# Gated pair units, two attention stages and routed experts on 1024 tokens

A Trainium2 kernel in raw Bass, and a series of changes to it. Each change is traced through the code, then its result is given.

The kernel builds one list of steps, `PLAN`, and every engine that walks it does so in the same order, running its own branch for each step. A tensor-engine step gets a number from `NUMBER`, uses PSUM bank number modulo 8, and counts up `pe_filled`; the engine that empties the bank counts up that bank's `bank_read`. `filled`, `was_read` and `fill` turn these counts into waits, so a bank is refilled only after its earlier content was read. The 1024 tokens are handled as two halves of 512, whose steps are interleaved in `PLAN`. Inputs and constants arrive by DMA, each behind a semaphore such as `d_const`, `d_low` or `d_b`.

## The inputs

The reference program's inputs, by name, type and shape:

~~~text
x: float32 [32, 32, 128]
cond_64: float32 [32, 64]
mask_BxS_bf1: bool [32, 32]
L0_cond_wt: float32 [8, 128]
L0_cond_wg: float32 [8, 64]
L0_cond_w_gate: float32 [8, 128, 64]
L0_cond_w_up: float32 [8, 128, 64]
L0_cond_w_down: float32 [8, 64, 128]
L0_cond_sw_gate: float32 [128, 128]
L0_cond_sw_up: float32 [128, 128]
L0_cond_sw_down: float32 [128, 128]
L0_attn_w_qkv: float32 [128, 384]
L0_attn_w_proj: float32 [128, 128]
L0_attn_b_proj: float32 [128]
L0_cond2_g_norm: float32 [128]
L0_cond2_Wq: float32 [128, 1024]
L0_cond2_Wkv: float32 [128, 128]
L0_cond2_q_scale: float32 [64]
L0_cond2_k_scale: float32 [64]
L0_cond2_null_attn_bias: float32 [16]
L0_cond2_w0: float32 [1, 128]
L0_cond2_b0: float32 [128]
L0_cond2_g0: float32 [128]
L0_cond2_w1: float32 [128, 128]
L0_cond2_b1: float32 [128]
L0_cond2_g1: float32 [128]
L0_cond2_w2: float32 [128, 16]
L0_cond2_b2: float32 [16]
L0_cond2_Wout: float32 [1024, 128]
L0_cond2_g_out: float32 [128]
L0_ffn_norm_w: float32 [128]
L0_ffn_router_w: float32 [128, 8]
L0_ffn_w1: float32 [8, 128, 256]
L0_ffn_w3: float32 [8, 128, 256]
L0_ffn_w2: float32 [8, 256, 128]
~~~

## The kernel

This version passes the check below. Parts that the changes do not touch are left out, as marked.

~~~python
from contextlib import ExitStack
import numpy as np
import concourse.bass as bass
from concourse import mybir
F32 = mybir.dt.float32
F32R = mybir.dt.float32r
U8 = mybir.dt.uint8
ALU = mybir.AluOpType
ACT = mybir.ActivationFunctionType
AX_X = mybir.AxisListType.X
P = 128
SEQ = 32
NSEQ = 32
D = 128
TOK = SEQ * NSEQ
HALF = 512
NH = TOK // HALF
TILES = TOK // P
TPH = HALF // P
SPT = P // SEQ
SPH = HALF // SEQ
E = 8
M = 64
PAIRS = E // 2
UNITS = PAIRS + 1
G = 64
F = 256
FC = F // P
LOOPS = 2
AH, AD = 16, 8
AG = 4
CH, CD = 16, 64
HP = CH // 2
KEYS = SEQ + 1
KC = 2 * KEYS
HC = 4 * KC
BANKS = 8
SM_COLS = HP * KC
NEG = -1.0e30
COLS = ["g_norm", "norm_w", "q_scale", "k_scale", "null_k"]
ROWS = [("b_proj", D), ("g_out", D), ("null_bias", CH), ("w0", D), ("b0", D), ("g0", D),
        ("b1", D), ("g1", D), ("b2", CH)]
def offsets(parts):
    at, out = 0, {}
    for name, width in parts:
        out[name] = (at, at + width)
        at += width
    return out, at
CONST_AT, CONST_W = offsets([
# ... lines 50 to 52 left out
WIDE_CONSTS = CONST_AT["position"][0]
PACK_A_AT, PACK_A_W = offsets([
    ("wt", E), ("s_gate", P), ("s_up", P), ("gate", PAIRS * P), ("up", PAIRS * P), ("down", PAIRS * D),
    ("s_down", D)])
PACK_B_AT, PACK_B_W = offsets([
    ("wqkv", 3 * D), ("wproj", D), ("cols", len(COLS)), ("wk", CD), ("wv", CD), ("router", E),
    ("rel_w1", D), ("rel_w2", CH)])
PACK_C_AT, PACK_C_W = offsets([("cond", NSEQ), ("wg", E)])
ROW_AT, ROW_W = offsets(ROWS)
def constants():
    c = np.zeros((P, CONST_W), np.float32)
    p = np.arange(P)
    def put(name, a):
        lo, hi = CONST_AT[name]
        c[:a.shape[0], lo:hi] = a.reshape(a.shape[0], hi - lo)
# ... lines 68 to 83 left out
    put("rank", np.tile(np.arange(E, 0, -1.0), (P, 1)))
# ... lines 85 to 87 left out
def make_plan():
    def a_units(h):
        for u in (PAIRS, *range(PAIRS)):
            yield from (("ga", h, u), ("ua", h, u))
    def attention_b(h, after):
        if after is None:
            return [st for t in range(TPH) for st in
                    [("bs", h, t), ("bv", h, t)] + [("bn", h, t - 1)] * (t > 0)] + [("bn", h, TPH - 1)]
        second = b_second(after)
        out = []
        for t in range(TPH + 2):
            out += second[t]
            out += [("bv", h, t - 1)] * (1 <= t <= TPH) + [("bs", h, t)] * (t < TPH)
            out += [("bn", h, t - 1)] * (1 <= t <= TPH)
        return out + [st for part in second[TPH + 2:] for st in part]
    def b_second(h):
        out = []
        for t in range(TPH + 2):
            part = []
            if t < TPH:
                part.append(("bt", h, t))
            if 0 <= t - 1 < TPH:
                part.append(("bp", h, t - 1))
            if 0 <= t - 2 < TPH:
                part.append(("bo", h, t - 2))
            out.append(part)
        return out + [[("ln", h)]]
    def c_first(h):
        yield from (("ln2", h), ("xn", h), ("ck", h))
        for hp in range(HP):
            yield ("cq", h, hp)
        yield from (("ck2", h), ("kT", h), ("ss", h))
        for t in range(TPH):
            yield ("cv", h, t)
        yield ("s2", h)
    def c_second(h):
        out = []
        for t in range(TPH + 5):
            part = []
            if t < TPH:
                part += [("bm", h, t), ("cs", h, t, 0), ("cs", h, t, 1), ("ca", h, t)]
            if 0 <= t - 1 < TPH:
                part += [("cm", h, t - 1)]
            if 0 <= t - 2 < TPH:
                part += [("cn", h, t - 2)]
            if 0 <= t - 3 < TPH:
                part += [("ct", h, t - 3, 0), ("ct", h, t - 3, 1)]
            if 0 <= t - 4 < TPH:
                part += [("cp", h, t - 4, 0), ("cp", h, t - 4, 1)]
            if 0 <= t - 5 < TPH:
                part += [("co", h, t - 5)]
            out.append(part)
        return out
    def prepare(l, h):
        return [("fn", l, h), ("fm", l, h), ("fT", l, h), ("fr", l, h), ("fw", l, h)]
    def experts(l, h):
        out = []
        for e in range(E + 1):
            if e < E:
                for f in range(FC):
                    out += [("g", l, h, e, f), ("u", l, h, e, f)]
            if e:
                out += [("y", l, h, e - 1)]
        return out
    def flat(parts):
        return [st for part in parts for st in part]
    def merge(a, b):
        at = sorted([((i + 0.5) / len(a), 0, i) for i in range(len(a))] +
                    [((i + 0.5) / len(b), 1, i) for i in range(len(b))])
        return [(a, b)[which][i] for _, which, i in at]
    units = [list(a_units(h)) for h in range(NH)]
    plan = [("xT", 0), ("lg", 0), ("xT", 1), ("lg", 1), ("w", 0), *units[0], ("w", 1), ("wT", 0)]
    plan += [("wB", 0, u) for u in range(PAIRS)]
    plan += [*units[1][:4], ("yT", 0), *units[1][4:], ("wT", 1)]
    plan += [("wB", 1, u) for u in range(PAIRS)]
    plan += [("bq", 0), ("bk", 0), ("yT", 1), *attention_b(0, None)]
    rel = [("rel1",), ("split_q", 0), ("relT1",), ("relM1",), ("split_q", 1), ("null",), ("relT2",),
           ("split", 0), ("relM2",), ("split", 1), ("bias", 0), ("split", 2), ("bias", 1)]
    plan += merge([("bq", 1), ("bk", 1), *attention_b(1, 0)], rel)
    splits = [("split", e) for e in range(3, E)]
    rest = flat(b_second(1))
    ahead = 7
    plan += merge([("ln2", 0), *rest[:ahead], ("xn", 0), ("ck", 0), *rest[ahead:]], splits)
    first = [list(c_first(h)) for h in range(NH)]
    second = [c_second(h) for h in range(NH)]
    plan += first[0][3:]
    plan += flat(second[0][:TPH])
    plan += merge(flat(second[0][TPH:]), first[1][:-TPH - 1])
    plan += merge(first[1][-TPH - 1:], prepare(0, 0))
    body = experts(0, 0)
    cut = len(body) * 5 // 8
    plan += merge(body[:cut], flat(second[1])) + merge(body[cut:], prepare(0, 1))
    for (l, h), after in (((0, 1), (1, 0)), ((1, 0), (1, 1)), ((1, 1), None)):
        body = experts(l, h)
        cut = len(body) // 2
        plan += body[:cut] + (merge(body[cut:], prepare(*after)) if after else body[cut:])
        if l == LOOPS - 1:
            plan.append(("out", h))
    return plan
PE_STEPS = {"xT", "lg", "ga", "ua", "wT", "wB", "yT", "relT1", "relM1", "relT2", "relM2", "bias", "null",
            "bq", "bk", "bv", "bs", "bt", "bp", "bo", "xn", "ck", "kT", "cv", "cq", "ss", "s2", "cs", "ct",
            "cp", "co", "fT", "fr", "g", "u", "y"}
PLAN = make_plan()
NUMBER = {s: n for n, s in enumerate(s for s in PLAN if s[0] in PE_STEPS)}
def layer_kernel(nc, x, pack_a, pack_b, pack_c, rows, null_v, key_mask, w_q, w_out, w13, w2, consts, out):
    with ExitStack() as ctx:
        def sb(name, shape, dt=F32):
            return ctx.enter_context(nc.sbuf_tensor(name, shape, dt))
        def sem(name):
            return ctx.enter_context(nc.semaphore(name))
        bank = [ctx.enter_context(nc.psum_tensor(f"bank{i}", [P, 512], F32)) for i in range(BANKS)]
        c_sb = sb("c_sb", [P, CONST_W])
        a_sb = sb("a_sb", [P, PACK_A_W])
        b_sb = sb("b_sb", [P, PACK_B_W])
        g_sb = sb("g_sb", [G, PACK_C_W])
        r_sb = sb("r_sb", [P, ROW_W])
        def const(name, parts=P):
            return c_sb[0:parts, CONST_AT[name][0]:CONST_AT[name][1]]
        def pack_a_at(name):
            return a_sb[:, PACK_A_AT[name][0]:PACK_A_AT[name][1]]
        def pack_b_at(name):
            return b_sb[:, PACK_B_AT[name][0]:PACK_B_AT[name][1]]
        def row(name, parts=P):
            return r_sb[0:parts, ROW_AT[name][0]:ROW_AT[name][1]]
        def column(name):
            n = PACK_B_AT["cols"][0] + COLS.index(name)
            return b_sb[:, n:n + 1]
        ident = const("ident")
        wt, wqkv, wproj = pack_a_at("wt"), pack_b_at("wqkv"), pack_b_at("wproj")
        gate = pack_a_at("gate").rearrange("p (u m) -> p u m", u=PAIRS)
        up = pack_a_at("up").rearrange("p (u m) -> p u m", u=PAIRS)
        down = pack_a_at("down").rearrange("p (u n) -> p u n", u=PAIRS)
        sel_r = sb("sel_r", [16, PAIRS * P], F32R)
        wqh = sb("wqh", [P, HP * P], F32R)
        wql = sb("wql", [P, HP * P], F32R)
# ... lines 223 to 232 left out
        SIL, HR = 4, 6
# ... lines 234 to 237 left out
        qg = big[:, 0:AG * HALF].rearrange("p (g t) -> p g t", g=AG)
        kj = big[:, AG * HALF:].rearrange("p (b j k) -> p b j k", b=SPH, j=4)
        qT = big[:, :].rearrange("p (c t) -> p c t", c=HP)
        sq = sb("sq", [P, 4, HALF])
        ssT = sb("ssT", [P, HALF])
        SMR = 5
# ... lines 244 to 256 left out
        def small(*shape):
            n = int(np.prod(shape))
            a = tiny[:, used[0]:used[0] + n]
            used[0] += n
            if len(shape) == 2:
                return a.rearrange("p (a b) -> p a b", a=shape[0])
            return a
# ... lines 264 to 310 left out
        def tokens_of(v, pairs=HP):
            return v.rearrange("p (c n) -> p c n", c=pairs)[:, :, 0:2 * SEQ].rearrange("p c (a k) -> p c a k", a=2)
        def nulls_of(v, pairs=HP):
            return v.rearrange("p (c n) -> p c n", c=pairs)[:, :, 2 * SEQ:KC]
        def over_keys(v, pairs=HP):
            return v.rearrange("p (c a) -> p c a", a=2).unsqueeze(3).broadcast_to([P, pairs, 2, SEQ])
        def bank_of(step):
            return bank[NUMBER[step] % BANKS]
        def filled(eng, step):
            eng.wait_ge(pe_filled, NUMBER[step] + 1)
        def read_out(ins, step):
            ins.then_inc(bank_read[NUMBER[step] % BANKS], 1)
        def was_read(eng, step):
            n = NUMBER[step]
            eng.wait_ge(bank_read[n % BANKS], n // BANKS + 1)
        def order(kind):
            return {st[1:]: n + 1 for n, st in enumerate(st for st in PLAN if st[0] == kind)}
# ... lines 328 to 332 left out
        def sm_slot(kind, h, t):
            return soft_n[(kind, h, t)] % SMR
        def sm_user_before(kind, h, t):
            n = soft_n[(kind, h, t)] - SMR
            if n < 0:
                return None
            k, hh, tt = soft[n]
            return ("bt", hh, tt) if k == "bs" else ("ct", hh, tt, 1)
        block = ctx.enter_context(nc.Block())
        @block.sync
        def _(sp):
# ... lines 344 to 350 left out
            sp.dma_start(b_sb[:], pack_b).then_inc(d_b, 16)
            sp.dma_start(c_sb[0:SEQ, WIDE_CONSTS:], consts[0:SEQ, WIDE_CONSTS:]).then_inc(d_low, 16)
            for b in range(SPT):
                src = key_mask.rearrange("(t b) k -> b t k", b=SPT)[b:b + 1].broadcast_to([SEQ, TILES, SEQ])
# ... lines 355 to 378 left out
        def split_load(eng, e):
            slot = (e + 2) % 4
            if slot < 2:
                eng.wait_ge(d_13[slot], 16 * (e // 4 + 1))
            else:
                eng.wait_ge(d_13[slot], 16 * (e // 4 + 1))
            return sq[:, slot, :]
        @block.tensor
        def _(pe):
            def fill(step):
                n = NUMBER[step]
                if n >= BANKS:
                    pe.wait_ge(bank_read[n % BANKS], n // BANKS)
                return bank[n % BANKS]
            def done(mm):
                mm.then_inc(pe_filled, 1)
            def three_pass(o, wh, wl, h):
                pe.matmul(o, wh, nTh[:, h, :], start=True, stop=False)
                pe.matmul(o, wl, nTh[:, h, :], start=False, stop=False)
                return pe.matmul(o, wh, nTl[:, h, :], start=False, stop=True)
            pe.wait_ge(d_const, 16)
            for st in PLAN:
# ... lines 401 to 430 left out
                elif kind == "wB":
                    h, u = a
                    pe.wait_ge(s["consts_r"], 1)
                    was_read(pe, ("wT", h))
                    mm = pe.matmul(o[:], sel_r[:, u * P:(u + 1) * P], wTr[:, h, :], start=True, stop=True)
                elif kind == "yT":
                    h, = a
                    for i in range(PAIRS):
                        was_read(pe, ("wB", h, i))
                    pe.matmul(o[:], pack_a_at("s_down"), hT[:, PAIRS, :], start=True, stop=False)
                    for u in range(PAIRS):
                        mm = pe.matmul(o[:], down[:, u, :], hT[:, u, :], start=False, stop=(u == PAIRS - 1))
                elif kind in ("relT1", "relT2"):
                    pe.wait_ge(s["rel_silu"], 1 if kind == "relT1" else 2)
                    mm = pe.transpose(o[:, 0:SEQ], rel[:, :], ident[0:SEQ, 0:SEQ])
                elif kind == "relM1":
                    pe.wait_ge(d_b, 16)
                    was_read(pe, ("relT1",))
                    mm = pe.matmul(o[0:SEQ, 0:D], relT[:, :], pack_b_at("rel_w1"), start=True, stop=True)
                elif kind == "relM2":
                    was_read(pe, ("relT2",))
                    mm = pe.matmul(o[0:SEQ, 0:CH], relT[:, :], pack_b_at("rel_w2"), start=True, stop=True)
                elif kind == "bias":
                    was_read(pe, ("relM2",))
                    pe.wait_ge(d_low, 16)
                    for k in range(a[0] * 16, a[0] * 16 + 16):
                        shift = const("toeplitz", SEQ)[:, 31 - k:63 - k]
                        for b in range(SPT):
                            mm = pe.matmul(o[b * SEQ:(b + 1) * SEQ, (k % 16) * CH:(k % 16 + 1) * CH], shift,
                                           rel_h[0:SEQ, :], start=True, stop=True)
                elif kind == "null":
                    pe.wait_ge(s["null_sq"], 1)
                    mm = pe.matmul(o[:, 0:1], const("ones_h2"), nk[:, 0:1], start=True, stop=True)
                elif kind in ("bq", "bk"):
                    h, = a
                    was_read(pe, ("yT", h))
                    pe.wait_ge(d_b, 16)
                    w = wqkv[:, 0:D] if kind == "bq" else wqkv[:, D:2 * D]
                    mm = pe.matmul(o[:], w, xyT[:, h, :], start=True, stop=True)
                elif kind == "bv":
                    h, t = a
                    for b in range(SPT):
                        y_b = xyT[:, h, t * P + b * SEQ:t * P + (b + 1) * SEQ]
                        for j in range(4):
                            w = wqkv[:, 2 * D:].rearrange("p (g j d) -> p g j d", g=AG, j=4)[:, :, j, :]
                            mm = pe.matmul(o[32 * j:32 * j + 32, b * SEQ:(b + 1) * SEQ], y_b, w,
                                           start=True, stop=True)
                elif kind == "bs":
                    h, t = a
                    was_read(pe, ("bq", h))
                    was_read(pe, ("bk", h))
                    for g in range(AG):
                        for b in range(SPT):
                            q0 = t * P + b * SEQ
                            mm = pe.matmul(o[b * SEQ:(b + 1) * SEQ, g * P:(g + 1) * P], qg[:, g, q0:q0 + SEQ],
                                           kj[:, t * SPT + b, :, :], start=True, stop=True)
                elif kind == "bt":
                    h, t = a
                    pe.wait_ge(s["p_norm"], h * TPH + t + 1)
                    src = sm[:, sm_slot("bs", h, t), :]
                    for g in range(AG):
                        mm = pe.transpose(o[:, g * P:(g + 1) * P], src[:, g * P:(g + 1) * P], ident)
# ... lines 493 to 503 left out
                elif kind == "bo":
                    h, t = a
                    was_read(pe, ("bp", h, t))
                    mm = pe.matmul(o[:, 0:D], oB[:, t % 2, :], wproj, start=True, stop=True)
                elif kind == "xn":
                    h, = a
                    pe.wait_ge(s["xn"], h + 1)
                    for t in range(TPH):
                        mm = pe.transpose(o[:, t * P:(t + 1) * P], z[:, h * TPH + t, :], ident)
                elif kind == "ck":
                    h, = a
                    was_read(pe, ("xn", h))
                    for t in range(TPH):
                        mm = pe.matmul(o[:, t * CD:(t + 1) * CD], nT[:, h, t * P:(t + 1) * P], pack_b_at("wk"),
# ... lines 518 to 531 left out
                elif kind == "cq":
                    h, hp = a
                    pe.wait_ge(s["n_lo"], n_order[("xn", h)])
                    pe.wait_ge(s["wq_lo"], hp // 4 + 1)
                    mm = three_pass(o[:], wqh[:, hp * P:(hp + 1) * P], wql[:, hp * P:(hp + 1) * P], h)
# ... lines 537 to 617 left out
        def _(act):
            def copy(o, i, **k):
                return act.activation(o, i, ACT.Copy, **k)
            act.wait_ge(d_const, 16)
            for st in PLAN:
                kind, a = st[0], st[1:]
                if kind == "xT":
                    filled(act, st)
                    read_out(copy(xyT[:, a[0], :], bank_of(st)[:]), st)
                elif kind == "lg":
                    h, = a
                    was_read(act, st)
                    act.activation(rt_p[h], rt_p[h], ACT.Exp, scale=0.5).then_inc(s["rt_exp"], 1)
                elif kind == "ga":
                    filled(act, st)
                    n = ga_order[a]
                    if n > SIL:
                        was_read(act, ("ua", *ga_list[n - SIL - 1]))
                    read_out(copy(sil[:, (n - 1) % SIL, :], bank_of(st)[:]), st)
                elif kind == "wT":
                    filled(act, st)
                    read_out(copy(wTr[:, a[0], :], bank_of(st)[0:2 * E, :]), st)
                elif kind == "yT":
                    filled(act, st)
                    read_out(copy(xyT[:, a[0], :], bank_of(st)[:]), st)
                elif kind in ("rel1", "relM1"):
                    act.wait_ge(s["rel_silu_in"], 1 if kind == "rel1" else 2)
                    act.activation(rel[:, :], rel[:, :], ACT.Silu).then_inc(s["rel_silu"], 1)
                elif kind in ("relT1", "relT2"):
                    filled(act, st)
                    read_out(copy(relT[:, :], bank_of(st)[:, 0:SEQ]), st)
                elif kind == "bq":
                    h, = a
                    filled(act, st)
                    if h:
                        filled(act, ("bs", h - 1, TPH - 1))
                    for g in range(AG):
                        ins = copy(qg[:, g, :], bank_of(st)[:], scale=const("mask_g")[:, g:g + 1])
                    read_out(ins, st)
                elif kind == "bs":
                    h, t = a
                    was_read(act, st)
                    v = sm[:, sm_slot("bs", h, t), 0:HALF]
                    act.activation(v, v, ACT.Exp).then_inc(s["b_exp"], 1)
                elif kind == "bt":
                    h, t = a
                    filled(act, st)
                    n = h * TPH + t
                    if n >= 2:
                        filled(act, ("bp", (n - 2) // TPH, (n - 2) % TPH))
                    read_out(copy(pT[:, t % 2, 0:HALF], bank_of(st)[:]), st)
                elif kind == "bp":
                    h, t = a
                    filled(act, st)
                    n = h * TPH + t
                    if n >= 2:
                        filled(act, ("bo", (n - 2) // TPH, (n - 2) % TPH))
                    read_out(copy(oB[:, t % 2, :], bank_of(st)[:, 0:P]), st)
                elif kind == "xn":
                    filled(act, st)
                    read_out(copy(nT[:, a[0], :], bank_of(st)[:], scale=column("g_norm")), st)
                elif kind == "kT":
                    h, = a
# ... lines 681 to 685 left out
                    for h2 in range(2):
                        r = slice(64 * h2, 64 * h2 + 64)
                        src = bank_of(st)[r, :].rearrange("p (b k) -> p b k", b=SPH)
                        dst = kTb[r, :, h2 * SEQ:(h2 + 1) * SEQ]
                        ins = copy(dst, src, scale=kscale8[r, :])
                    read_out(ins, st)
                elif kind == "cq":
                    h, hp = a
# ... lines 694 to 696 left out
                    else:
                        filled(act, ("bs", NH - 1, TPH - 1))
                    read_out(copy(qT[:, hp, :], bank_of(st)[:]), st)
                elif kind == "s2":
                    h, = a
# ... lines 702 to 708 left out
                elif kind == "ct":
# ... lines 710 to 714 left out
                    else:
                        filled(act, ("bp", NH - 1, TPH - 2 + n))
                    read_out(copy(pT[0:KC, t % 2, c * HALF:(c + 1) * HALF], bank_of(st)[0:KC, :]), st)
                elif kind == "fT":
                    filled(act, st)
# ... lines 720 to 731 left out
        def _(pool):
            n_chain = [0]
            def link(ins):
                n_chain[0] += 1
                ins.then_inc(pool_chain, 1)
                pool.wait_ge(pool_chain, n_chain[0])
            power = const("power")
            pool.memset(kTb[:, :, :], 0.0).then_inc(s["zero"], 1)
            pool.wait_ge(d_const, 16)
            for st in PLAN:
                kind, a = st[0], st[1:]
                if kind == "lg":
# ... lines 744 to 747 left out
                    c = g_sb[:, h * SPH:(h + 1) * SPH].unsqueeze(2).broadcast_to([G, SPH, SEQ])
                    pool.tensor_copy(cond_x.rearrange("g (b t) -> g b t", b=SPH), c).then_inc(s["cond"], 1)
                elif kind == "w":
                    h, = a
# ... lines 752 to 832 left out
        def _(dve):
            n_chain = [0]
            def link(ins):
                n_chain[0] += 1
                ins.then_inc(dve_chain, 1)
                dve.wait_ge(dve_chain, n_chain[0])
            def route_start(st, h):
                filled(dve, st)
                lv = bank_of(st)[:, 0:TPH * E].rearrange("p (t e) -> p t e", t=TPH)
                link(dve.tensor_reduce(rt_max, lv, AX_X, ALU.max))
                ins = dve.tensor_tensor(rt_p[h], lv, rt_max.unsqueeze(2).broadcast_to([P, TPH, E]), ALU.subtract)
                read_out(ins, st)
            def over(v):
                return v.unsqueeze(2).broadcast_to([P, TPH, E])
            def route_finish(h, count, eps):
                p, w = rt_p[h], rt_w[h]
                rank = const("rank").unsqueeze(1).broadcast_to([P, TPH, E])
                dve.wait_ge(s["rt_exp"], count)
                link(dve.tensor_reduce(rt_s, p, AX_X, ALU.add))
                link(dve.reciprocal(rt_s, rt_s))
                link(dve.tensor_tensor(p, p, over(rt_s), ALU.mult))
                def best(src, taken):
                    link(dve.tensor_reduce(rt_s, src, AX_X, ALU.max))
                    link(dve.tensor_tensor(rt_a, src, over(rt_s), ALU.is_equal))
                    link(dve.tensor_tensor(rt_a, rt_a, rank, ALU.mult))
                    link(dve.tensor_reduce(rt_s, rt_a, AX_X, ALU.max))
                    link(dve.tensor_tensor(taken, rt_a, over(rt_s), ALU.is_equal))
# ... lines 860 to 864 left out
                link(dve.tensor_reduce(rt_s, rt_b, AX_X, ALU.add))
                link(dve.tensor_scalar(rt_s, rt_s, eps, None, ALU.add))
                link(dve.reciprocal(rt_s, rt_s))
                link(dve.tensor_tensor(w, rt_b, over(rt_s), ALU.mult))
            def rel_norm(src, gain, add, n):
                r = rel[:, :]
                if add is not None:
                    link(dve.tensor_tensor(r, src, row(add, SEQ), ALU.add))
                link(dve.bn_stats(rel_s[0:SEQ, 0:6], r))
                link(dve.bn_aggr(rel_s[0:SEQ, 6:8], rel_s[0:SEQ, 0:6]))
                dve.tensor_scalar(rel_s[0:SEQ, 8:9], rel_s[0:SEQ, 7:8], 1e-5, None, ALU.add).then_inc(s["relvar"], 1)
                dve.wait_ge(s["relr"], n)
                link(dve.tensor_scalar(r, r, rel_s[0:SEQ, 6:7], rel_s[0:SEQ, 9:10], ALU.subtract, ALU.mult))
                dve.tensor_tensor(r, r, row(gain, SEQ), ALU.mult).then_inc(s["rel_silu_in"], 1)
            def split_n(st, h):
                was_read(dve, st)
                dve.tensor_copy(nTh[:, h, :], nT[:, h, :]).then_inc(s["n_hi"], 1)
                dve.wait_ge(s["n_hi"], n_order[st])
                dve.tensor_tensor(nTl[:, h, :], nT[:, h, :], nTh[:, h, :].bitcast(F32),
                                  ALU.subtract).then_inc(s["n_lo"], 1)
            def z_norm(h, t):
                i = h * TPH + t
                dve.wait_ge(s["zr"], i + 1)
                link(dve.tensor_scalar(z[:, i, :], z[:, i, :], zmv[:, i, 0:1], zr[:, i:i + 1], ALU.subtract,
                                       ALU.mult))
                dve.tensor_tensor(z[:, i, :], z[:, i, :], row("g_out"), ALU.mult).then_inc(s["z"], 1)
            def square(h, hp):
                n = h * HP + hp
                was_read(dve, ("cq", h, hp))
                if hp >= 4:
                    dve.wait_ge(s["ssmm"], h * (HP - 1) + hp - 3)
                elif h:
                    filled(dve, ("ss", h - 1))
                else:
                    dve.wait_ge(s["w13_lo"], E)
                v = qT[:, hp, :]
                dve.tensor_tensor(sq[:, hp % 4, :], v, v, ALU.mult).then_inc(s["sq"], 1)
            dve.wait_ge(d_const, 16)
            for st in PLAN:
                kind, a = st[0], st[1:]
                if kind == "lg":
                    route_start(st, a[0])
                    if a[0] == 1:
                        dve.wait_ge(d_low, 16)
                        dve.tensor_copy(sel_r[:, :], const("select", 16)).then_inc(s["consts_r"], 1)
                elif kind == "w":
                    h, = a
                    route_finish(h, h + 1, 1e-20)
                    link(dve.tensor_copy(rt_hi[:, :, :], rt_w[h]))
                    dve.tensor_copy(wpk[h][:, :, 0:E], rt_hi[:, :, :].bitcast(F32))
                    dve.tensor_tensor(wpk[h][:, :, E:], rt_w[h], rt_hi[:, :, :].bitcast(F32),
                                      ALU.subtract).then_inc(s["wpk"], 1)
                elif kind == "ua":
                    h, u = a
                    n = ga_order[a]
                    was_read(dve, ("ga", h, u))
                    v = sil[:, (n - 1) % SIL, :]
                    dve.scalar_tensor_tensor(v, v, 0.01, v, ALU.mult, ALU.max).then_inc(s["leaky"], 1)
                    filled(dve, st)
                    if h:
                        filled(dve, ("yT", h - 1))
                    dve.wait_ge(s["leaky"], n)
                    read_out(dve.tensor_tensor(hT[:, u, :], v, bank_of(st)[:], ALU.mult), st)
# ... lines 928 to 932 left out
                elif kind == "rel1":
                    dve.wait_ge(d_row, 16)
                    dve.wait_ge(d_low, 16)
                    link(dve.tensor_scalar(rel[:, :], row("w0", SEQ), const("position", SEQ), None, ALU.mult))
                    rel_norm(rel[:, :], "g0", "b0", 1)
                    dve.wait_ge(d_mask, 16 * SPT)
                    dve.tensor_scalar(mneg[:, :, :], mask_u8[:, :].rearrange("p (t k) -> p t k", k=SEQ),
                                      -NEG, NEG, ALU.mult, ALU.add).then_inc(s["mneg"], 1)
                elif kind == "relM1":
                    filled(dve, st)
                    r = rel[:, :]
                    read_out(dve.tensor_tensor(r, bank_of(st)[0:SEQ, 0:D], row("b1", SEQ), ALU.add), st)
                    was_read(dve, st)
                    rel_norm(r, "g1", None, 2)
                elif kind == "relM2":
                    filled(dve, st)
                    read_out(dve.tensor_tensor(rel_h[0:SEQ, :], bank_of(st)[0:SEQ, 0:CH], row("b2", SEQ), ALU.add),
                             st)
                elif kind == "bias":
# ... lines 952 to 954 left out
                    pv = bank_of(st)[:, 0:16 * CH].rearrange("p (k c a) -> p k c a", k=16, a=2)
                    cv = const("causal")[:, k0:k0 + 16].unsqueeze(2).unsqueeze(3).broadcast_to([P, 16, HP, 2])
                    read_out(dve.tensor_tensor(out_v, pv, cv, ALU.add), st)
                    if a[0] == 1:
                        dve.tensor_copy(nulls_of(bias[:, :]), row("null_bias").rearrange("p (c a) -> p c a", a=2)
                                        ).then_inc(s["bias"], 1)
                elif kind == "null":
                    dve.wait_ge(d_b, 16)
                    dve.tensor_scalar(kscale8[:, :], column("k_scale"), column("q_scale"), 8.0, ALU.mult,
                                      ALU.mult).then_inc(s["kscale"], 1)
                    dve.tensor_tensor(nk[:, 0:1], column("null_k"), column("null_k"),
                                      ALU.mult).then_inc(s["null_sq"], 1)
                    filled(dve, st)
                    ins = dve.tensor_scalar(nk[:, 1:2], bank_of(st)[:, 0:1], 1e-24, None, ALU.max)
                    read_out(ins, st)
                    dve.wait_ge(s["null_p"], 1)
                    dve.wait_ge(s["kscale"], 1)
                    link(dve.tensor_scalar(nk[:, 3:4], column("null_k"), nk[:, 2:3], kscale8[:, :], ALU.mult,
                                           ALU.mult))
                    dve.wait_ge(s["zero"], 1)
                    for h2 in range(2):
                        r = slice(64 * h2, 64 * h2 + 64)
                        dve.tensor_copy(kTb[r, :, 2 * SEQ + h2:2 * SEQ + h2 + 1],
                                        nk[r, 3:4].unsqueeze(1).broadcast_to([64, SPH, 1])).then_inc(s["null_kT"], 1)
                elif kind == "bk":
                    h, = a
                    filled(dve, st)
                    if h:
                        filled(dve, ("bs", h - 1, TPH - 1))
                    for j in range(4):
                        ins = dve.tensor_scalar(kj[:, :, j, :], bank_of(st)[:].rearrange("p (b k) -> p b k", b=SPH),
                                                const("mask_j")[:, j:j + 1], None, ALU.mult)
                    read_out(ins, st)
                elif kind == "bv":
                    h, t = a
                    filled(dve, st)
                    if h:
                        filled(dve, ("bp", h - 1, t))
                    v = vB[:, t, :].rearrange("p (n j d) -> p n j d", j=4, d=AD)
                    pv = bank_of(st)[:, 0:D].rearrange("p (n d) -> p n d", d=AD)
                    n = SPT * AG
                    read_out(dve.tensor_tensor(
                        v, pv.unsqueeze(2).broadcast_to([P, n, 4, AD]),
                        const("mask_v").unsqueeze(1).unsqueeze(3).broadcast_to([P, n, 4, AD]), ALU.mult), st)
                elif kind == "bs":
                    h, t = a
                    filled(dve, st)
                    before = sm_user_before("bs", h, t)
                    if before:
                        filled(dve, before)
                    n = h * TPH + t
                    if n >= 2:
                        was_read(dve, ("bs", (n - 2) // TPH, (n - 2) % TPH))
                    pv = bank_of(st)[:].rearrange("p (h k) -> p h k", h=AH)
                    link(dve.tensor_reduce(b_max[n % 2], bank_of(st)[:].rearrange("p (h k) -> p k h", h=AH), AX_X, ALU.max))
                    v = sm[:, sm_slot("bs", h, t), 0:HALF].rearrange("p (h k) -> p h k", h=AH)
                    read_out(dve.tensor_tensor(v, pv, b_max[n % 2].unsqueeze(1).broadcast_to([P, AH, SEQ]), ALU.subtract),
                             st)
                elif kind == "bn":
# ... lines 1014 to 1016 left out
                    if n > 2:
                        dve.wait_ge(s["p_norm"], n - 2)
                    v = sm[:, sm_slot("bs", h, t), 0:HALF].rearrange("p (h k) -> p k h", h=AH)
                    link(dve.tensor_reduce(b_sum[n % 2], v, AX_X, ALU.add))
                    dve.reciprocal(b_sum[n % 2], b_sum[n % 2]).then_inc(s["b_rsum"], 1)
# ... lines 1022 to 1027 left out
                elif kind == "ln":
                    h, = a
                    for t in range(TPH):
                        was_read(dve, ("bo", h, t))
                        link(dve.bn_stats(stats[:, t, :], xb[:, h * TPH + t, :]))
                        ins = dve.bn_aggr(mean_var[h][:, t, :], stats[:, t, :])
                    link(ins)
                    dve.tensor_scalar(rstd[h], mean_var[h][:, :, 1], 1e-5, None, ALU.add).then_inc(s["var"], 1)
                elif kind == "ln2":
                    h, = a
                    dve.wait_ge(s["rstd"], h + 1)
                    for t in range(TPH):
                        ins = dve.tensor_scalar(z[:, h * TPH + t, :], xb[:, h * TPH + t, :], mean_var[h][:, t, 0:1],
                                                rstd[h][:, t:t + 1], ALU.subtract, ALU.mult)
                    ins.then_inc(s["xn"], 1)
                elif kind == "xn":
                    split_n(st, a[0])
                elif kind == "ck":
                    h, = a
                    filled(dve, st)
# ... lines 1048 to 1053 left out
                    link(dve.tensor_reduce(ssk, kd[:, :, 0, :], AX_X, ALU.add))
                    dve.tensor_scalar(ssk, ssk, 1e-24, None, ALU.max).then_inc(s["kss"], 1)
                elif kind == "ck2":
                    h, = a
                    dve.wait_ge(s["rk"], h + 1)
                    for i in range(2):
                        ins = dve.tensor_tensor(kd[:, :, i, :], kt[:, :, :], rk.unsqueeze(2).broadcast_to([P, TPH, CD]),
                                                ALU.mult)
                    ins.then_inc(s["kd"], 1)
                elif kind == "cv":
                    h, t = a
# ... lines 1065 to 1135 left out
                elif kind == "co":
# ... lines 1137 to 1142 left out
                    link(dve.bn_aggr(zmv[:, i, :], zstats[:, t % 2, :]))
                    dve.tensor_scalar(zvar[:, i:i + 1], zmv[:, i, 1:2], 1e-5, None, ALU.add).then_inc(s["zvar"], 1)
                    if t:
                        z_norm(h, t - 1)
# ... lines 1147 to 1207 left out
def kernel(**inputs):
    import concourse.bacc as _bacc
    from concourse.bass_utils import run_bass_kernel_spmd as _run
    def arr(name):
        return np.asarray(inputs[name])
    def pack(table, width, parts, values):
        a = np.zeros((parts, width), np.float32)
        for name, (lo, hi) in table.items():
            a[:, lo:hi] = values[name].reshape(parts, hi - lo)
        return a
    cond = arr("cond_64")
    pairs = lambda w: w.reshape(PAIRS, 2, D, M).transpose(2, 0, 1, 3)
    cols = np.stack([arr("L0_cond2_g_norm"), arr("L0_ffn_norm_w"), np.tile(arr("L0_cond2_q_scale"), 2),
                     np.tile(arr("L0_cond2_k_scale"), 2), np.tile(cond[0], 2)], 1)
# ... lines 1222 to 1247 left out
    args = [nc.dram_tensor(f"in_{k}", v.shape, mybir.dt.from_np(v.dtype), kind="ExternalInput").ap()
            for k, v in arrays.items()]
    out = nc.dram_tensor("out_0", (TOK, D), F32, kind="ExternalOutput").ap()
# ... lines 1251 to 1254 left out
~~~

## The check

Each version is built for the chip and then run in the instruction-level simulator with its race detector on. The run must end, and the outputs must be finite and agree with the reference within bounds. A version can fail by a data race (a PSUM bank conflict among them), a semaphore race, a deadlock, NaN or inf, wrong values, a read of memory that it has not written, or a refusal by the build. The simulator fills memory that was never written with NaN and refuses most reads of bytes that still belong to an earlier tile.

## Change 1, to the kernel above

~~~diff
--- before.py
+++ after.py
@@ -452,7 +452,6 @@
                     mm = pe.matmul(o[0:SEQ, 0:CH], relT[:, :], pack_b_at("rel_w2"), start=True, stop=True)
                 elif kind == "bias":
                     was_read(pe, ("relM2",))
-                    pe.wait_ge(d_low, 16)
                     for k in range(a[0] * 16, a[0] * 16 + 16):
                         shift = const("toeplitz", SEQ)[:, 31 - k:63 - k]
                         for b in range(SPT):
@@ -653,6 +652,15 @@
                         filled(act, ("bs", h - 1, TPH - 1))
                     for g in range(AG):
                         ins = copy(qg[:, g, :], bank_of(st)[:], scale=const("mask_g")[:, g:g + 1])
+                    read_out(ins, st)
+                elif kind == "bk":
+                    h, = a
+                    filled(act, st)
+                    if h:
+                        filled(act, ("bs", h - 1, TPH - 1))
+                    for j in range(4):
+                        ins = copy(kj[:, :, j, :], bank_of(st)[:].rearrange("p (b k) -> p b k", b=SPH),
+                                   scale=const("mask_j")[:, j:j + 1])
                     read_out(ins, st)
                 elif kind == "bs":
                     h, t = a
@@ -976,15 +984,6 @@
                         r = slice(64 * h2, 64 * h2 + 64)
                         dve.tensor_copy(kTb[r, :, 2 * SEQ + h2:2 * SEQ + h2 + 1],
                                         nk[r, 3:4].unsqueeze(1).broadcast_to([64, SPH, 1])).then_inc(s["null_kT"], 1)
-                elif kind == "bk":
-                    h, = a
-                    filled(dve, st)
-                    if h:
-                        filled(dve, ("bs", h - 1, TPH - 1))
-                    for j in range(4):
-                        ins = dve.tensor_scalar(kj[:, :, j, :], bank_of(st)[:].rearrange("p (b k) -> p b k", b=SPH),
-                                                const("mask_j")[:, j:j + 1], None, ALU.mult)
-                    read_out(ins, st)
                 elif kind == "bv":
                     h, t = a
                     filled(dve, st)
~~~

The change drops the tensor engine's `d_low` wait before the `bias` matmuls and moves the `bk` evacuation into `kj` from the vector engine to the scalar engine. Two things are to be checked: whether the `toeplitz` columns of `c_sb` have landed before `bias` reads them, and whether each write of `kj` is ordered against the `bs` matmuls that read it.

The `bias` step keeps `was_read(pe, ("relM2",))`. That read is the vector engine's `dve.tensor_tensor(rel_h[0:SEQ, :], ...)`. The vector engine walks `PLAN` in order, `rel` lists `rel1` before `relM2`, and the `rel1` branch runs `dve.wait_ge(d_low, 16)`. The awaited count therefore implies `d_low` at 16. The printed kernel reads `toeplitz` behind `d_const` and `d_low`, and both still precede the matmuls.

`bs` waits with `was_read(pe, ("bk", h))`, a count on `bank_read` that any engine may raise. The scalar engine, a strict FIFO, issues four copies into `kj` and puts `read_out` on the last, as its `bq` branch does for `qg`.

For h = 1 the copies follow `filled(act, ("bs", h - 1, TPH - 1))`. That step is number 44, so the wait is for 45 fills. The Trainium skill's page "TensorE: Matmul & The Clock Gate" states that matmuls complete in program order, so all half-0 readers of `kj` have finished. `mask_j` spans 128 partitions, beyond the 32 rows of `d_low`, and `act.wait_ge(d_const, 16)` precedes it as for `mask_g`.

Verdict: it passes the check.

Result: the version passed the check.

## Change 2, to the kernel above

~~~diff
--- before.py
+++ after.py
@@ -452,7 +452,6 @@
                     mm = pe.matmul(o[0:SEQ, 0:CH], relT[:, :], pack_b_at("rel_w2"), start=True, stop=True)
                 elif kind == "bias":
                     was_read(pe, ("relM2",))
-                    pe.wait_ge(d_low, 16)
                     for k in range(a[0] * 16, a[0] * 16 + 16):
                         shift = const("toeplitz", SEQ)[:, 31 - k:63 - k]
                         for b in range(SPT):
~~~

The change removes the tensor engine's own `d_low` wait from the `bias` step, leaving the wait on the read of `relM2`. Two things are to be checked: whether the `relM2` read that `bias` awaits comes after a wait on `d_low` by the vector engine, and whether the transfer counted by `d_low` covers the `toeplitz` part of `c_sb` that `bias` reads.

The remaining line is `was_read(pe, ("relM2",))`, a wait for `bank_read[n % BANKS]` at `n // BANKS + 1`. Step n + 8 may refill that bank only at this same count, so the read of `relM2` itself must supply the last increment. The vector engine makes that read, with `dve.tensor_tensor(rel_h[0:SEQ, :], ...)`. In `rel`, `rel1` is entry 0 and `relM2` entry 8, and `merge` keeps each list's order. The `rel1` branch contains `dve.wait_ge(d_low, 16)`, so the vector engine cannot issue the awaited read until `d_low` stands at 16. The order runs from the DMA to the vector engine and from there to the tensor engine.

`d_low` is raised by the one transfer into `c_sb[0:SEQ, WIDE_CONSTS:]`, and 16 is its full count. `bias` takes `const("toeplitz", SEQ)`, 32 rows, in slices `31 - k:63 - k` for k from 0 to 31. The printed kernel makes this read behind `d_const` and `d_low`. `pe.wait_ge(d_const, 16)` stays at the engine's start, and `d_low` is implied by the `relM2` read, so both transfers have landed.

Verdict: it passes the check.

Result: the version passed the check.

## Change 3, to the kernel above

~~~diff
--- before.py
+++ after.py
@@ -900,6 +900,7 @@
                 v = qT[:, hp, :]
                 dve.tensor_tensor(sq[:, hp % 4, :], v, v, ALU.mult).then_inc(s["sq"], 1)
             dve.wait_ge(d_const, 16)
+            dve.tensor_copy(sel_r[:, :], const("select", 16)).then_inc(s["consts_r"], 1)
             for st in PLAN:
                 kind, a = st[0], st[1:]
                 if kind == "lg":
~~~

The change adds a copy of `select` into `sel_r`, with an increment of `consts_r`, right after the vector engine's `d_const` wait, and keeps the later copy in `lg`. Two things are to be checked: whether the 16 rows of `select` in `c_sb` have landed once `d_const` reaches 16, and whether the `wB` matmuls, waiting for `consts_r` at 1, are ordered after both writes of `sel_r`.

`const("select", 16)` takes 16 rows of `c_sb`. In `lg` the copy of these columns stands directly under `dve.wait_ge(d_low, 16)`, and `rel1` makes its own `d_low` wait before it reads `position`, so the wait in `lg` is there for `select`. `d_low` counts a separate transfer, `c_sb[0:SEQ, WIDE_CONSTS:]`, which the sync engine issues after the load of `b_sb`. The Trainium skill's page "DMA: Bandwidth & Descriptors" gives a DMA's own full semaphore count as the sign that its data landed. The added copy has only `d_const` in front of it and is the vector engine's first instruction. It reads `select` columns that the `d_low` transfer has not yet written.

The early copy alone lifts `consts_r` to 1. The first `wB` is step 15 on bank 7, and its `fill` awaits the read of `("ua", 0, 0)`, step 7, which follows `lg` of half 1 in the vector engine's FIFO. On a chip the later copy would thus replace the bad values first, but the check refuses the unwritten read.

Verdict: it reads memory that it has not written, or goes out of bounds.

Result: the version read memory that it had not written, or went out of bounds.

~~~text
RuntimeError: Attempt to read data for sbuf tensor c_sb (id: 6) accessed memory that's uninitialized
~~~

## Change 4, on top of change 1

~~~diff
--- before.py
+++ after.py
@@ -160,10 +160,12 @@
     plan += [("wB", 0, u) for u in range(PAIRS)]
     plan += [*units[1][:4], ("yT", 0), *units[1][4:], ("wT", 1)]
     plan += [("wB", 1, u) for u in range(PAIRS)]
-    plan += [("bq", 0), ("bk", 0), ("yT", 1), *attention_b(0, None)]
+    start = attention_b(0, None)
+    at = start.index(("bs", 0, TPH - 1)) + 1
+    plan += [("bq", 0), ("bk", 0), ("yT", 1), *start[:at], ("bq", 1), ("bk", 1), *start[at:]]
     rel = [("rel1",), ("split_q", 0), ("relT1",), ("relM1",), ("split_q", 1), ("null",), ("relT2",),
            ("split", 0), ("relM2",), ("split", 1), ("bias", 0), ("split", 2), ("bias", 1)]
-    plan += merge([("bq", 1), ("bk", 1), *attention_b(1, 0)], rel)
+    plan += [rel[0]] + merge(attention_b(1, 0), rel[1:])
     splits = [("split", e) for e in range(3, E)]
     rest = flat(b_second(1))
     ahead = 7
~~~

The change lists `bq` and `bk` of half 1 right after the last `bs` of half 0, and puts `rel1` ahead of the merge of `attention_b(1, 0)` with the other `rel` steps. Two things are to be checked: whether `qg` and `kj` are rewritten only after every half-0 `bs` matmul has read them, and whether every wait in the reordered steps is met by work listed earlier in `PLAN`.

In the new list `bs` of half 0, tile 3, is tensor-engine step 44, `bq` of half 1 is 45 and `bk` is 46. The scalar engine writes both `qg` and `kj` in the version it starts from, and before either write it runs `filled(act, ("bs", h - 1, TPH - 1))`, here 45 fills. By the Trainium skill's page "TensorE: Matmul & The Clock Gate" matmuls complete in program order, so the 16 matmuls of step 44 and all earlier `bs` have read `qg` and `kj`. The half-1 `bs` then wait for the reads of steps 45 and 46.

`bq` and `bk` await the read of `("yT", 1)`, step 37, listed before `start`. The `fill` of step 45 reuses bank 5, last held by step 37, and step 46 reuses bank 6, last held by step 38, the first `bs`. `rel1` awaits input DMAs and work of its own step. `relT1`, `relM1`, `relM2` and `bias` keep their order behind it, so `d_low` is still awaited by the vector engine before `bias`. Each wait between steps named here points backward in `PLAN`.

Verdict: it passes the check.

Result: the version passed the check.
